# A change to a kernel

A Trainium2 kernel in raw Bass. Each change is traced through the code before it is run; then its result is given, and at the end why.

## The inputs

From the reference program:

~~~python
kernel_name = 'mk_conv_seq_d4_conv_nhwc768_r2_ee526c'
~~~

The reference program's inputs, by name, type and shape:

~~~text
x: float32 [2, 64, 64, 384]
L0_conv_w1: float32 [2, 8, 48, 48]
L0_conv_b1: float32 [2, 8, 48]
L0_conv_w2: float32 [2, 8, 48, 48]
L0_conv_b2: float32 [2, 8, 48]
L1_conv_ln1_g: float32 [384]
L1_conv_ln1_b: float32 [384]
L1_conv_ln2_g: float32 [384]
L1_conv_ln2_b: float32 [384]
L1_conv_w1: float32 [2, 8, 48, 48]
L1_conv_b1: float32 [2, 8, 48]
L1_conv_w2: float32 [2, 8, 48, 48]
L1_conv_b2: float32 [2, 8, 48]
L1_conv_mlp_w1: float32 [384, 1536]
L1_conv_mlp_b1: float32 [1536]
L1_conv_mlp_w2: float32 [1536, 384]
L1_conv_mlp_b2: float32 [384]
L2_conv_w1r: float32 [48, 48]
L2_conv_w1i: float32 [48, 48]
L2_conv_b1: float32 [48, 2]
L2_conv_w2r: float32 [48, 48]
L2_conv_w2i: float32 [48, 48]
L2_conv_b2: float32 [48, 2]
L3_conv_w1: float32 [8, 48, 48, 2]
L3_conv_b1: float32 [8, 48, 2]
L3_conv_w2: float32 [8, 48, 48, 2]
L3_conv_b2: float32 [8, 48, 2]
~~~

## The kernel

This version passes the check below. Parts that the changes do not touch are left out, as marked.

~~~python
from contextlib import ExitStack
import concourse.bass as bass
from concourse import mybir
ALU = mybir.AluOpType
ACT = mybir.ActivationFunctionType
F32 = mybir.dt.float32
F32R = mybir.dt.float32r
P = 128
BATCH, SIDE, CHANNELS = 2, 64, 384
BLOCKS, BLOCK = 8, 48
PAIR = 2 * BLOCK
PAIRS = CHANNELS // PAIR
ROWPAIRS = SIDE * SIDE // P
CHUNK = 4
CHUNKS = ROWPAIRS // CHUNK
HALF = SIDE // 2
HIDDEN = 4 * CHANNELS
KC, HC = CHANNELS // P, HIDDEN // P
TOKENS = 4 * P
TILES = BATCH * SIDE * SIDE // TOKENS
LAG = 2
WPART = 2 * CHANNELS
WPARTS = KC * HIDDEN // WPART
LAMBDA = 0.01
ONE_ROW = PAIR
ONE_GELU = 8.0
# ... lines 27 to 60 stand in the diff
        self.chain = chain_base
        self.n = len(self.groups)
        self.split = kh == SIDE
        self.skip = 0
# ... lines 65 to 69 left out
def first_of(i):
    return isinstance(i, int) and i == 0
# ... lines 72 to 74 left out
def make_layers():
    layers, base = [], 0
    for index, (kh, fwd, inv, act, shrink, norm) in enumerate([
            (SIDE, 1.0, 1.0 / (SIDE * SIDE), ACT.Relu, True, False),
            (HALF, 1.0 / SIDE, 1.0 / SIDE, ACT.Gelu, False, True),
            (SIDE, 1.0 / SIDE, 1.0 / SIDE, ACT.Relu, True, False),
            (SIDE, 1.0 / SIDE, 1.0 / SIDE, ACT.Relu, True, False)]):
        layers.append(Layer(index, kh, fwd, inv, act, shrink, norm, base))
# ... lines 83 to 86 left out
def build(nc, x, consts, spectral, ln1, lncol_in, cols, w1, w2, b2, out):
    layers = make_layers()
    with ExitStack() as ctx:
        def sb(name, shape):
            return ctx.enter_context(nc.sbuf_tensor(name, shape, F32))
        def sbr(name, shape):
            return ctx.enter_context(nc.sbuf_tensor(name, shape, F32R))
        def sem(name):
            return ctx.enter_context(nc.semaphore(name))
        after = [nc.dram_tensor(f"after_{n}", (BATCH, SIDE * SIDE, CHANNELS), F32).ap() for n in range(4)]
        layer_in = [x, after[0], after[2], after[3]]
        layer_out = [after[0], after[1], after[3], out]
        UNIT = ROWPAIRS * PAIR
        const = sb("const", [P, C_COLS])
# ... lines 101 to 103 left out
        colp = sb("colp", [P, HC + 2 * KC])
        stat = sb("stat", [P, 4, 6])
        mv = sb("mv", [P, BATCH * ROWPAIRS, 2])
        rstd = sb("rstd", [P, BATCH * ROWPAIRS])
        mv2 = sb("mv2", [P, 2, 4, 2])
        rstd2 = sb("rstd2", [P, 2, 4])
        power = sb("power", [P, 1])
        eps = sb("eps", [P, 1])
        counts = sb("counts", [P, 4])
        d6h, d6l = sbr("d6h", [P, P]), sbr("d6l", [P, P])
        w1h, w1l = sbr("w1h", [P, KC * HIDDEN]), sbr("w1l", [P, KC * HIDDEN])
        w2h, w2l = sbr("w2h", [P, KC * HIDDEN]), sbr("w2l", [P, KC * HIDDEN])
        with ExitStack() as scope:
            def sb(name, shape, dtype=F32):
                return scope.enter_context(nc.sbuf_tensor(name, shape, dtype))
            with nc.sbuf_tensor("wraw", [P, WPART], F32) as wraw, \
                    nc.sbuf_tensor("st", [P, BATCH * ROWPAIRS, PAIRS, 6], F32) as st:
                pass
            sb("early", [P, 2 * 4 * CHANNELS])
# ... lines 123 to 130 stand in the diff
            h = sb("h", [P, 2, 2, 2 * P])
            clamp = sb("clamp", [P, 4 * PAIR])
            u = sb("u", [P, 2, 2, 2 * PAIR])
            v = sb("v", [P, SIDE, 2, HALF])
            vth, vtl = sb("vth", [P, 2, CHUNK * PAIR], F32R), sb("vtl", [P, 2, CHUNK * PAIR], F32R)
            wstage = sb("wstage", [P, 2, W_COLS])
            w = sb("w", [P, 2, W_COLS])
            wh, wl = sb("wh", [P, 2, ROWS], F32R), sb("wl", [P, 2, ROWS], F32R)
            xs = (sb("xs0", [P, UNIT]), xs1)
        with ExitStack() as scope:
            def sb(name, shape, dtype=F32):
                return scope.enter_context(nc.sbuf_tensor(name, shape, dtype))
# ... lines 143 to 145 left out
            xh = sb("xh", [P, 2, 4, CHANNELS])
            om = sb("om", [P, 2, 4, CHANNELS])
            mt = sb("mt", [P, KC, TOKENS])
            mth, mtl = sb("mth", [P, 2, KC, TOKENS], F32R), sb("mtl", [P, 2, KC, TOKENS], F32R)
# ... lines 150 to 158 stand in the diff
        basis_high, basis_low = sem("basis_high"), sem("basis_low")
        x_loaded = [[sem(f"x_loaded{b}{part}") for part in range(PARTS)] for b in range(BATCH)]
        stored = [[sem(f"stored{b}{part}") for part in range(PARTS)] for b in range(BATCH)]
        w_loaded, w_ready = sem("w_loaded"), sem("w_ready")
        f1_done, t_done, f2_done, m1_done = sem("f1_done"), sem("t_done"), sem("f2_done"), sem("m1_done")
        m2_done, f5_done, tt_done, f6_done = sem("m2_done"), sem("f5_done"), sem("tt_done"), sem("f6_done")
        y_ready, z_ready, zf_ready, h_ready = sem("y_ready"), sem("z_ready"), sem("zf_ready"), sem("h_ready")
# ... lines 166 to 172 stand in the diff
        wpart_loaded, wpart_high, wpart_low = sem("wpart_loaded"), sem("wpart_high"), sem("wpart_low")
        m_loaded = [sem("m_loaded0"), sem("m_loaded1")]
        m_stored = [sem("m_stored0"), sem("m_stored1")]
        st2_done, mv2_ready, rs2_step, rstd2_ready = sem("st2_done"), sem("mv2_ready"), sem("rs2_step"), sem("rstd2_ready")
        xh_ready, skip_ready = sem("xh_ready"), sem("skip_ready")
        turned, mt_ready, mt_high, mt_low = sem("turned"), sem("mt_ready"), sem("mt_high"), sem("mt_low")
        mm1_done, g_ready, g_high, g_low = sem("mm1_done"), sem("g_ready"), sem("g_high"), sem("g_low")
        mm2_done, om_ready = sem("mm2_done"), sem("om_ready")
        def basis(col, width=P):
            return const[:, col:col + width]
# ... lines 183 to 185 left out
        ident = basis(C_ID)
# ... lines 187 to 197 left out
        def tile_view(a, n):
            return a.rearrange("b (n j p) c -> p (b n) j c", p=P, j=4)[:, bass.ds(n, 1)].rearrange("p o j c -> p (o j) c")
        block = ctx.enter_context(nc.Block())
        @block.sync
# ... lines 202 to 208 stand in the diff
                sp.dma_start(part_buffer(xs[b], part),
                             part_view(layer_in[L.index], b, i, part)).then_inc(x_loaded[b][part], 16)
            def spectral_layer(L, loaded, following):
                if not loaded:
                    for part in range(PARTS):
                        load_part(L, 0, 0, part)
                    sp.dma_start(const[:, C_D2:], consts[:, C_D2:]).then_inc(s_const, 16)
# ... lines 216 to 218 left out
                if L.index == 0:
                    split_loads(0)
                def body(i, last):
                    if not last or following:
                        sp.wait_ge(w_ready, W_STEPS * (PAIRS * L.index + 1) + i * W_STEPS)
                        load_weights(following if last else L, 0 if last else i + 1)
                    for b in range(BATCH):
                        if L.index == 1 and last and b == 1:
                            for part in range(PARTS):
                                sp.wait_ge(stored[0][part], 16 * PAIRS * (L.index + 1))
                            for r in range(2):
                                sp.dma_start(xm[:, r], tile_view(after[1], r)).then_inc(m_loaded[r], 16)
                        for part in range(PARTS):
                            sp.wait_ge(res_ready, CHUNKS * (L.units + b) + PART_CHUNKS * (part + 1) + i * (2 * CHUNKS))
# ... lines 233 to 236 left out
                            elif following:
                                sp.wait_ge(stored[b][part], 16 * (PAIRS * L.index + 1))
# ... lines 239 to 242 left out
            def split_loads(matrix):
                for m in range(WPARTS):
                    if matrix or m:
                        sp.wait_ge(wpart_low, matrix * WPARTS + m)
                    if matrix == 0:
                        src = w1[m // 2 * P:(m // 2 + 1) * P, m % 2 * WPART:(m % 2 + 1) * WPART]
                    else:
                        src = w2[2 * m * P:2 * (m + 1) * P, :].rearrange("(k p) n -> p k n", p=P)
                    dst = wraw[:, :] if matrix == 0 else wraw[:, :].rearrange("p (k n) -> p k n", k=2)
                    sp.dma_start(dst, src).then_inc(wpart_loaded, 16)
                if matrix:
                    sp.dma_start(lnrow[:, :, :], ln1.rearrange("a c -> (a c)").partition_broadcast(P)
                                 .rearrange("p (a c) -> p a c", a=2)).then_inc(s_wts, 16)
                    sp.dma_start(lncol[0:PAIR, :, :], lncol_in).then_inc(s_wts, 16)
                    sp.dma_start(colp[:, :], cols).then_inc(s_wts, 16)
            def token_mlp_moves():
                for part in range(PARTS):
                    sp.wait_ge(stored[1][part], 16 * PAIRS * 2)
                sp.dma_start(b2row[:, :], b2.partition_broadcast(P)).then_inc(s_wts, 16)
                def body(i, last):
                    for r in range(2):
                        if last and r == 1:
                            for n in range(2):
                                sp.wait_ge(m_stored[n], 16 * TILES // (2 * BATCH))
# ... lines 267 to 269 left out
                        sp.wait_ge(om_ready, 4 * (r + 1) + i * 8)
                        sp.dma_start(tile_view(after[2], 2 * i + r), om[:, r]).then_inc(m_stored[r], 16)
                        if not last:
                            sp.dma_start(xm[:, r], tile_view(after[1], 2 * i + (2 + r))).then_inc(m_loaded[r], 16)
                iterate(sp, TILES // 2, body)
                for r in range(2):
                    sp.wait_ge(m_stored[r], 16 * TILES // 2)
# ... lines 277 to 283 left out
            for b in range(BATCH):
                for part in range(PARTS):
                    sp.wait_ge(stored[b][part], 16 * PAIRS * 4)
        @block.tensor
        def _(pe):
            pe.wait_ge(s_first, 16)
            def f1(L, b, i, k):
                if L.norm:
                    pe.wait_ge(centred, CHUNKS * b + k + 1 + i * (2 * CHUNKS))
                    src = res[:, b]
                else:
                    if k % PART_CHUNKS == 0:
                        pe.wait_ge(x_loaded[b][k // PART_CHUNKS], 16 * (PAIRS * L.index + 1) + i * 16)
                    src = xs[b]
                if k >= 2:
                    pe.wait_ge(y_ready, CHUNKS * (L.units + b) + k - 1 + i * (2 * CHUNKS))
                for j in range(CHUNK):
                    r = CHUNK * k + j
                    mm = pe.matmul(ps[0:PAIR, F1_BANKS[k % 2], j * P:(j + 1) * P],
                                   src[:, r * PAIR:(r + 1) * PAIR], basis(C_D1), start=True, stop=True)
                mm.then_inc(f1_done, 1)
            def post(L, b, i, t, beside):
                base = CHUNKS * (L.units + b)
                if t == 0:
                    pe.wait_ge(v_ready, L.chain + (b + 1) * L.n + i * (2 * L.n))
                    if beside:
                        pe.wait_ge(y_ready, base + 2 * CHUNKS - 1 + i * (2 * CHUNKS))
                    elif L.norm:
                        pe.wait_ge(mt_ready, KC)
                def to_frequencies():
                    if t < CHUNKS:
                        for j in range(CHUNK):
                            r = 2 * (CHUNK * t + j)
                            mm = pe.transpose(ps[:, TT_BANKS[t], j * PAIR:(j + 1) * PAIR],
                                              v[0:PAIR, r:r + 2].rearrange("p a b c -> p (a b c)"),
                                              ident[0:PAIR, 0:PAIR])
                        mm.then_inc(tt_done, 1)
                def to_columns():
                    k = t - POST_SKEW
                    if k >= 0:
# ... lines 324 to 326 left out
                        for m, (d, data) in enumerate([(d6h, vth), (d6h, vtl), (d6l, vth)]):
                            mm = pe.matmul(ps[:, F6_BANKS[k % 2], 0:CHUNK * PAIR], d[:, :], data[:, k % 2, :],
                                           start=m == 0, stop=m == 2)
                        mm.then_inc(f6_done, 1)
                for part in (to_frequencies, to_columns) if t == POST_SKEW else (to_columns, to_frequencies):
                    part()
            def turn(r, i, k):
                if k == 0:
                    pe.wait_ge(xh_ready, 4 * (r + 1) + i * 8)
                if k >= 2:
                    pe.wait_ge(mt_ready, KC * r + k - 1 + i * (2 * KC))
                for j in range(4):
                    mm = pe.transpose(ps[:, TURN_BANKS[k % 2], j * P:(j + 1) * P],
                                      xh[:, r, j, k * P:(k + 1) * P], ident)
                mm.then_inc(turned, 1)
            def chain(L, b, i, before, after):
                done = L.chain + b * L.n
                step = 2 * L.n
                if before:
                    before_done = CHUNKS * (before[0].units + before[1] + 1)
# ... lines 347 to 353 stand in the diff
                            pe.wait_ge(res_ready, before_done + before[2] * (2 * CHUNKS))
                        if k >= 1:
                            pe.wait_ge(v_ready, done + k + i * step)
                        for half, pos, col, width, to, first, final in L.groups[k][4]:
                            mm = pe.matmul(ps[0:PAIR, F5_BANK, to:to + width],
# ... lines 359 to 365 stand in the diff
                            pe.wait_ge(res_ready, before_done - 1 + before[2] * (2 * CHUNKS))
                        npos = L.groups[k][2]
                        to = ps[:, M2_BANK, 0:npos * 2 * PAIR].rearrange("p (a q n c) -> p a q n c", a=2, q=npos, n=2)
                        for pos in range(npos):
                            for n in range(2):
                                mm = pe.matmul(to[:, :, pos, n], h[0:ROWS, k % 2, n, pos * P:(pos + 1) * P],
# ... lines 372 to 378 stand in the diff
                        else:
                            pe.wait_ge(zf_ready, done + k + 1 + i * step)
                        if k == 0 and b == 0:
                            pe.wait_ge(w_ready, W_STEPS * (PAIRS * L.index + 1) + i * W_STEPS)
                        width = L.groups[k][2] * P
                        for n in range(2):
# ... lines 385 to 413 stand in the diff
                            post(*before, p, True)
                    k = t
                    if k < L.n:
                        if k == 0:
                            if L.norm:
                                pe.wait_ge(shifted, b + 1 + i * 2)
                            else:
                                pe.wait_ge(y_ready, CHUNKS * (L.units + b + 1) + i * (2 * CHUNKS))
                        s0, slots = L.groups[k][0:2]
                        for j in range(slots):
                            mm = pe.transpose(ps[:, T_BANK, j * PAIR:(j + 1) * PAIR],
                                              y[0:PAIR, s0 + j].rearrange("p a b -> p (a b)"),
                                              ident[0:PAIR, 0:PAIR])
                        mm.then_inc(t_done, 1)
                    if before and t < len(POST_BESIDE):
                        for p in POST_BESIDE[t][1]:
                            post(*before, p, True)
# ... lines 431 to 438 stand in the diff
                        f1(L, 0, 0, k)
                    if L.index > 0:
                        pe.wait_ge(om_ready, 4 * TILES)
# ... lines 442 to 444 left out
                def body(i, last):
                    before = (previous, 1, PAIRS - 1) if first_of(i) else (L, 1, i - 1)
                    after = (L, 0, i + 1) if not last else (following, 0, 0)
                    chain(L, 0, i, before if before[0] else None, (L, 1, i))
                    chain(L, 1, i, (L, 0, i), after if after[0] else None)
# ... lines 450 to 453 left out
            def token_mlp():
                def first(r, i, n):
                    if n == 0:
                        pe.wait_ge(mt_low, KC * (r + 1) + i * (2 * KC))
                    if n >= 2:
                        pe.wait_ge(g_ready, HC * r + n - 1 + i * (2 * HC))
                    for k in range(KC):
                        at = slice(k * HIDDEN + n * P, k * HIDDEN + (n + 1) * P)
                        for m, (a, b) in enumerate([(w1h, mth), (w1h, mtl), (w1l, mth)]):
                            mm = pe.matmul(ps[:, MM1_BANKS[n % 2], :], a[:, at], b[:, r, k, :],
                                           start=k == 0 and m == 0, stop=k == KC - 1 and m == 2)
                    mm.then_inc(mm1_done, 1)
                def second(r, i, n):
# ... lines 467 to 469 left out
                    at = slice(n * CHANNELS, (n + 1) * CHANNELS)
                    for j in range(4):
                        part = slice(j * P, (j + 1) * P)
                        for m, (a, b) in enumerate([(gh, w2h), (gh, w2l), (gl, w2h)]):
                            mm = pe.matmul(ps[:, MM2_BANKS[j], 0:CHANNELS], a[:, n % 4, part], b[:, at],
                                           start=n == 0 and m == 0, stop=n == HC - 1 and m == 2)
                        if n == HC - 1:
                            mm.then_inc(mm2_done, 1)
                def tile(r, i, following):
                    for t in range(HC + LAG):
                        if t < HC:
                            first(r, i, t)
                        if 0 <= t - TURN_AT < KC and following:
                            turn(*following, t - TURN_AT)
# ... lines 484 to 496 left out
        def _(act):
            def f1(L, b, i, k):
                act.wait_ge(f1_done, CHUNKS * (L.units + b) + k + 1 + i * (2 * CHUNKS))
                r = 2 * CHUNK * k
# ... lines 501 to 507 stand in the diff
                act.activation(to, src, ACT.Identity, scale=gcol[0:PAIR, 0:1]).then_inc(y_ready, 1)
                if k == CHUNKS - 1:
                    act.wait_ge(y_ready, CHUNKS * (L.units + b + 1) + i * (2 * CHUNKS))
                    act.activation(y[0:PAIR, 0, 0, :], y[0:PAIR, 0, 0, :], ACT.Identity,
                                   bias=gcol[0:PAIR, 1:2]).then_inc(shifted, 1)
            def post(L, b, i, t):
                if t < CHUNKS:
# ... lines 515 to 517 left out
                    act.activation(vth[:, t % 2, :], ps[:, TT_BANKS[t], 0:CHUNK * PAIR],
                                   ACT.Copy).then_inc(vt_high, 1)
            def turn(r, i, k):
                act.wait_ge(turned, KC * r + k + 1 + i * (2 * KC))
                act.activation(mt[:, k, :], ps[:, TURN_BANKS[k % 2], :], ACT.Identity,
                               scale=colp[:, HC + k:HC + k + 1],
                               bias=colp[:, HC + KC + k:HC + KC + k + 1]).then_inc(mt_ready, 1)
            def chain(L, b, i, before, after):
                done = L.chain + b * L.n
                step = 2 * L.n
                if before:
# ... lines 529 to 542 stand in the diff
                        for n in range(2):
# ... lines 544 to 555 stand in the diff
                            post(*before, p)
                    k = t
                    if k < L.n:
                        act.wait_ge(t_done, done + k + 1 + i * step)
                        n = L.groups[k][1] * PAIR
                        act.activation(z[:, k % 2, 0:n], ps[:, T_BANK, 0:n], ACT.Copy).then_inc(z_ready, 1)
                    if before and t < len(POST_BESIDE):
                        for p in POST_BESIDE[t][1]:
                            post(*before, p)
# ... lines 565 to 574 stand in the diff
                        act.activation(wpart(w1h, w2h, n), wraw[:, :], ACT.Copy).then_inc(wpart_high, 1)
            def spectral_layer(L, previous, following):
                if not previous:
                    for k in range(CHUNKS):
                        f1(L, 0, 0, k)
                def body(i, last):
                    before = (previous, 1, PAIRS - 1) if first_of(i) else (L, 1, i - 1)
                    after = (L, 0, i + 1) if not last else (following, 0, 0)
                    chain(L, 0, i, before if before[0] else None, (L, 1, i))
                    chain(L, 1, i, (L, 0, i), after if after[0] else None)
# ... lines 585 to 588 left out
            def token_mlp():
                def first(r, i, n):
                    act.wait_ge(mm1_done, HC * r + n + 1 + i * (2 * HC))
                    wait_past(act, g_low, HC * r + n - 1 + i * (2 * HC))
                    act.activation(g[:, n % 2, :], ps[:, MM1_BANKS[n % 2], :], ACT.Gelu,
                                   bias=colp[:, n:n + 1]).then_inc(g_ready, 1)
                    act.wait_ge(g_ready, HC * r + n + 1 + i * (2 * HC))
                    act.activation(gh[:, n % 4, :], g[:, n % 2, :], ACT.Copy).then_inc(g_high, 1)
                def tile(r, i, following):
                    for t in range(HC):
                        first(r, i, t)
                        if 0 <= t - TURN_AT < KC and following:
                            turn(*following, t - TURN_AT)
# ... lines 602 to 606 left out
            spectral_layer(layers[0], None, layers[1])
            spectral_layer(layers[1], layers[0], None)
            token_mlp()
            spectral_layer(layers[2], None, layers[3])
# ... lines 611 to 616 stand in the diff
            dve.tensor_tensor(d6l[:, :], basis(C_D6), d6h[:, :], ALU.subtract).then_inc(basis_low, 1)
            def chain(L, b, i, before, last):
                done = L.chain + b * L.n
                step = 2 * L.n
                urgent = L.norm or last
                shrunk = done - L.skip
                if before:
# ... lines 624 to 630 stand in the diff
                        if L.shrink:
                            dve.tensor_scalar(clamp[:, 0:2 * n], ps[:, M2_BANK, 0:2 * n], LAMBDA, -LAMBDA,
                                              ALU.min, ALU.max).then_inc(clamped, 1)
                            dve.wait_ge(clamped, shrunk + k + 1 + i * step)
                        for half in range(2):
                            rows = slice(half * SIDE, (half + 1) * SIDE)
                            for ri in range(2):
                                at = slice(ri * n, (ri + 1) * n)
                                to = u[ri * SIDE:(ri + 1) * SIDE, k % 2, half, 0:n]
                                if L.shrink:
                                    ins = dve.tensor_tensor(to, ps[rows, M2_BANK, at], clamp[rows, at], ALU.subtract)
# ... lines 642 to 660 stand in the diff
                    if before and before[0].index == 0:
                        if urgent:
                            start = AGGREGATE_AT[L.index] - CHUNKS // 2 + 1
                            chunks = range(2 * (t - start), 2 * (t - start) + 2)
# ... lines 665 to 670 left out
            def beside(L, b, i, last, t):
                if L.index == 0 and first_of(i) and t in SPLIT_STEPS:
                    split(b * WPARTS + SPLIT_STEPS[t])
                if L.norm:
                    unit = (1, i) if b == 0 else None if last else (0, i + 1)
                else:
                    unit = (0, 0) if L.index == 0 and last and b == 1 else None
                if unit:
                    if first_of(unit[1]) and t == AGGREGATE_AT[L.index]:
                        aggregate(unit[0])
                    n = t - (L.n - 1)
                    if 0 <= n < CHUNKS // 2:
                        centre(*unit, 2 * n)
                        centre(*unit, 2 * n + 1)
# ... lines 685 to 691 stand in the diff
                dve.tensor_tensor(wpart(w1l, w2l, n), wraw[:, :], wpart(w1h, w2h, n),
                                  ALU.subtract).then_inc(wpart_low, 1)
            def aggregate(b):
                dve.wait_ge(st_done, (2 * PAIRS - 1 + b) * ROWPAIRS)
                for r in range(b * ROWPAIRS, (b + 1) * ROWPAIRS):
                    dve.bn_aggr(mv[:, r, :], st[:, r].rearrange("p a b -> p (a b)")).then_inc(mv_ready, 1)
            def centre(b, i, k):
# ... lines 699 to 702 left out
                if k == 0:
                    if first_of(i):
                        dve.wait_ge(mv_ready, (b + 1) * ROWPAIRS)
                        dve.wait_ge(rstd_ready, b + 1)
                for r in range(k * CHUNK, (k + 1) * CHUNK):
                    at, row = slice(r * PAIR, (r + 1) * PAIR), b * ROWPAIRS + r
                    ins = dve.tensor_scalar(res[:, b, at], xs[b][:, at], mv[:, row, 0:1], rstd[:, row:row + 1],
                                            ALU.subtract, ALU.mult)
                ins.then_inc(centred, 1)
            def post(L, b, i, t):
                base = CHUNKS * (L.units + b)
                k = t - POST_SKEW
                if k == 0:
                    if L.norm:
                        dve.wait_ge(sum_ready, b + 1 + i * 2)
                    else:
                        for part in range(PARTS):
                            dve.wait_ge(x_loaded[b][part], 16 * (PAIRS * L.index + 1) + i * 16)
                    if not L.norm and not (L.index == 0 and first_of(i)):
                        for part in range(PARTS):
                            dve.wait_ge(stored[b][part], 16 * PAIRS * L.index + i * 16)
                if k >= 0:
                    dve.wait_ge(f6_done, base + k + 1 + i * (2 * CHUNKS))
                    at = slice(k * CHUNK * PAIR, (k + 1) * CHUNK * PAIR)
                    dve.tensor_tensor(res[:, b, at], ps[:, F6_BANKS[k % 2], 0:CHUNK * PAIR], xs[b][:, at],
                                      ALU.add).then_inc(res_ready, 1)
                if t < CHUNKS:
                    dve.wait_ge(vt_high, base + t + 1 + i * (2 * CHUNKS))
                    dve.tensor_tensor(vtl[:, t % 2, :], ps[:, TT_BANKS[t], 0:CHUNK * PAIR], vth[:, t % 2, :],
                                      ALU.subtract).then_inc(vt_low, 1)
# ... lines 733 to 745 left out
            def normalise(r, i):
                dve.wait_ge(mv2_ready, 4 * (r + 1) + i * 8)
                dve.wait_ge(rstd2_ready, r + 1 + i * 2)
                for j in range(4):
                    dve.tensor_scalar(xh[:, r, j, :], xm[:, r, j, :], mv2[:, r, j, 0:1], rstd2[:, r, j:j + 1],
                                      ALU.subtract, ALU.mult).then_inc(xh_ready, 1)
            def split_input(r, i, k):
                dve.wait_ge(mt_ready, KC * r + k + 1 + i * (2 * KC))
                dve.tensor_copy(mth[:, r, k, :], mt[:, k, :]).then_inc(mt_high, 1)
                dve.wait_ge(mt_high, KC * r + k + 1 + i * (2 * KC))
                dve.tensor_tensor(mtl[:, r, k, :], mt[:, k, :], mth[:, r, k, :],
                                  ALU.subtract).then_inc(mt_low, 1)
# ... lines 758 to 768 left out
            def token_mlp():
                def split_hidden(r, i, n):
                    dve.wait_ge(g_high, HC * r + n + 1 + i * (2 * HC))
                    dve.tensor_tensor(gl[:, n % 4, :], g[:, n % 2, :], gh[:, n % 4, :],
                                      ALU.subtract).then_inc(g_low, 1)
# ... lines 774 to 783 left out
                def tile(r, i, following):
                    for t in range(HC):
                        split_hidden(r, i, t)
                        if following:
# ... lines 788 to 791 left out
                            if 0 <= t - TURN_AT < KC:
# ... lines 793 to 804 left out
        def _(pool):
            pool.memset(power[:, :], -0.5).then_inc(rs_step, 1)
            pool.memset(eps[:, :], LN_EPS).then_inc(rs_step, 1)
            pool.wait_ge(s_const, 16)
            def weights(L, i):
                pool.wait_ge(w_loaded, 16 * (PAIRS * L.index + 1) + i * 16)
# ... lines 811 to 836 stand in the diff
                pool.tensor_tensor(gcol[0:PAIR, :], lncol[0:PAIR, bass.ds(i, 1), :].rearrange("p o a -> p (o a)"),
                                   const[0:PAIR, C_SIGN + 3:C_SIGN + 5], ALU.mult).then_inc(gcol_ready, 1)
            def gain(b, i):
                rv = res[:, b, :].rearrange("p (r c) -> p r c", c=PAIR)
                gain = lnrow[:, 0:1, bass.ds(i * PAIR, PAIR)].to_broadcast([P, ROWPAIRS, PAIR])
                pool.wait_ge(f1_done, CHUNKS * (layers[1].units + b + 1) + i * (2 * CHUNKS))
                pool.tensor_tensor(rv, rv, gain, ALU.mult).then_inc(gained, 1)
            def residual(b, i):
                xv = xs[b][:, :].rearrange("p (r c) -> p r c", c=PAIR)
                rv = res[:, b, :].rearrange("p (r c) -> p r c", c=PAIR)
                shift = lnrow[:, 1:2, bass.ds(i * PAIR, PAIR)].to_broadcast([P, ROWPAIRS, PAIR])
# ... lines 848 to 851 left out
            def spectral_layer(L, previous, following):
                def body(i, last):
                    if L.norm:
                        gain(1, i)
                        residual(1, i)
                    if not last:
                        if L.norm:
# ... lines 859 to 876 left out
            def root(b):
                at = slice(b * ROWPAIRS, (b + 1) * ROWPAIRS)
                pool.wait_ge(mv_ready, (b + 1) * ROWPAIRS)
                pool.tensor_tensor(rstd[:, at], mv[:, at, 1], eps[:, :].to_broadcast([P, ROWPAIRS]), ALU.add).then_inc(rs_step, 1)
                pool.wait_ge(rs_step, 3 + b)
                pool.tensor_tensor(rstd[:, at], rstd[:, at], power[:, :].to_broadcast([P, ROWPAIRS]), ALU.pow).then_inc(rstd_ready, 1)
            def token_mlp():
                def root2(r, i):
                    pool.wait_ge(mv2_ready, 4 * (r + 1) + i * 8)
                    pool.tensor_tensor(rstd2[:, r, :], mv2[:, r, :, 1], eps[:, :].to_broadcast([P, 4]), ALU.add).then_inc(rs2_step, 1)
                    pool.wait_ge(rs2_step, r + 1 + i * 2)
                    pool.tensor_tensor(rstd2[:, r, :], rstd2[:, r, :], power[:, :].to_broadcast([P, 4]), ALU.pow).then_inc(rstd2_ready, 1)
# ... lines 889 to 900 left out
def host_constants():
    import numpy as np
    n, f = np.arange(SIDE), 2 * np.pi / SIDE
    half = np.arange(HALF)
    col = np.stack([np.cos(f * np.outer(n, half)), -np.sin(f * np.outer(n, half))], 1)
    col[:, 1, 0] = (-1.0) ** n
    d1 = np.kron(np.eye(2), col.reshape(SIDE, SIDE))
    inv = 2 * col.transpose(1, 2, 0)
    inv[:, 0] /= 2
    d6 = np.kron(np.eye(2), inv.reshape(SIDE, SIDE))
    c, s = np.cos(f * np.outer(n, n)), np.sin(f * np.outer(n, n))
    o = np.zeros((SIDE, SIDE))
    d2 = np.block([[c, -s], [s, c]])
    d2a, d2b = np.block([[c, -s], [o, o]]), np.block([[o, o], [c, -s]])
    d5 = np.block([[c, s], [-s, c]])
    d5a = np.block([[c, o], [-s, o]])
    def pair(first):
        m = np.zeros((2, 2, HALF, 2, 2 * SIDE))
# ... lines 919 to 937 stand in the diff
    t[:, ONE_ROW, BIAS] = one
    return t
def kernel(**inputs):
    import numpy as np
    import concourse.bacc as bacc
    from concourse.bass_utils import run_bass_kernel_spmd
    a = {k: np.asarray(t) for k, t in inputs.items()}
    def all_blocks(t):
        return np.broadcast_to(t, (BLOCKS,) + t.shape)
    spectral = np.stack([
# ... lines 948 to 955 left out
    arrays = {
        "x": a["x"].reshape(BATCH, SIDE * SIDE, CHANNELS),
# ... lines 958 to 974 left out
~~~

## The check

Each version is built for the chip and then run in the instruction-level simulator with its race detector on. The run must end, and the outputs must be finite and agree with the reference within bounds. A version can fail by a data race, a semaphore race, a deadlock, NaN or inf, wrong values, a read of memory that it has not written, or a refusal by the build. The simulator fills memory that was never written with NaN and refuses most reads of bytes that still belong to an earlier tile.

## Change 1, to the kernel above

~~~diff
--- before.py
+++ after.py
@@ -27,34 +27,35 @@
 LN_EPS = 1e-5
 (C_D1, C_ID, C_D2, C_D2A, C_D2B, C_D5, C_D6) = [P * n for n in range(7)]
 C_D5P, C_D5P0, C_SIGN = 7 * P, 9 * P, 11 * P
-C_COLS = C_SIGN + 5
+C_COLS = C_SIGN + 6
 ROWS = PAIR + 1
+MIX = SIDE + BLOCK
 SECOND, BIAS = ROWS, ROWS + PAIR
 W_COLS = BIAS + 1
 PARTS = 4
 PART_CHUNKS = CHUNKS // PARTS
 W_STEPS = 8
-STAGES = 6
+STAGES = 5
 POST_SKEW = 2
 POST_STEPS = CHUNKS + POST_SKEW
-POST_BESIDE = (((), (2,)), ((3,), (4, 5)), ((6,), (7,)), ((8, 9), ()))
-F1_BESIDE = ((0,), (1,), (2, 3), (4, 5, 6), (7,))
+POST_BESIDE = (((), (2, 3)), ((4,), (5, 6)), ((7,), (8, 9)))
+F1_BESIDE = ((0, 1), (2, 3), (4, 5, 6), (7,))
 class Layer:
     def __init__(self, index, kh, forward, inverse, act, shrink, norm, chain_base):
         self.index, self.kh = index, kh
         self.forward, self.inverse = forward, inverse
         self.act, self.shrink, self.norm = act, shrink, norm
         if kh == SIDE:
-            self.groups = [(0, 1, 1, [(0, SIDE, C_D2A, [0]), (SIDE, SIDE, C_D2B, [0])],
+            self.groups = [(0, 1, 1, [(0, C_D2A), (0, C_D2B)],
                             [(0, 0, C_D5, SIDE, 0, True, True), (1, 0, C_D5, SIDE, SIDE, True, True)])]
             for s in range(1, HALF, 4):
                 n = min(4, HALF - s)
-                self.groups.append((s, n, 2, [(0, SIDE, C_D2, [0, 2]), (SIDE, SIDE, C_D2, [1, min(3, n - 1)])],
+                self.groups.append((s, n, 2, [(j, C_D2) for j in range(n)],
                                     [(j % 2, j // 2, C_D5, P, j * P, True, True) for j in range(n)]))
         else:
             self.groups = []
             for s in range(0, HALF, 4):
-                rows = [(j * HALF, HALF, C_D2A if s + j == 0 else C_D2, [j]) for j in range(4)]
+                rows = [(j, C_D2A if s + j == 0 else C_D2) for j in range(4)]
                 items = [(j, 0, C_D5P0 if s + j == 0 else C_D5P, 2 * P, 2 * j * P, True, True) for j in range(2)]
                 self.groups.append((s, 4, 1, rows, items))
         self.units = index * 2 * PAIRS
@@ -123,8 +124,7 @@
             xs1 = sb("xs1", [P, UNIT])
             res = sb("res", [P, 2, UNIT])
             y = sb("y", [P, HALF, 2, SIDE])
-            z = sb("z", [P, 2, 4 * PAIR])
-            zs = sb("zs", [P, 2, 4 * PAIR])
+            z = sb("z", [P, 2, 4 * PAIR + SIDE - BLOCK])
             with nc.sbuf_tensor("zf", [P, 2, 2, 2 * P], F32) as zf:
                 pass
             zfh, zfl = sb("zfh", [P, 2, 2, 2 * P], F32R), sb("zfl", [P, 2, 2, 2 * P], F32R)
@@ -150,9 +150,9 @@
             gh = sb("gh", [P, 4, TOKENS], F32R)
             b2row = sb("b2row", [P, CHANNELS])
         ps = ctx.enter_context(nc.psum_tensor("ps", [P, 8, 512], F32))
-        T_BANK, F2_BANK, T2_BANK, M1_BANK, M2_BANK, F5_BANK = range(6)
+        T_BANK, F2_BANK, SPARE_BANK, M1_BANK, M2_BANK, F5_BANK = range(6)
         F1_BANKS = (6, 7)
-        TT_BANKS = (6, M1_BANK, 7, 6, M1_BANK, 7, 6, 7)
+        TT_BANKS = (6, SPARE_BANK, 7, 6, SPARE_BANK, 7, 6, 7)
         F6_BANKS = (M2_BANK, F5_BANK)
         TURN_BANKS, MM1_BANKS, MM2_BANKS = (6, 7), (4, 5), (0, 1, 2, 3)
         s_first, s_const, s_wts = sem("s_first"), sem("s_const"), sem("s_wts")
@@ -166,7 +166,7 @@
         zf_low = sem("zf_low")
         clamped, u_ready, v_ready = sem("clamped"), sem("u_ready"), sem("v_ready")
         vt_high, vt_low, res_ready = sem("vt_high"), sem("vt_low"), sem("res_ready")
-        t2_done, zs_ready = sem("t2_done"), sem("zs_ready")
+        z_padded = sem("z_padded")
         gcol_ready, shifted = sem("gcol_ready"), sem("shifted")
         centred, gained, ln_step, sum_ready = sem("centred"), sem("gained"), sem("ln_step"), sem("sum_ready")
         st_done, mv_ready, rs_step, rstd_ready = sem("st_done"), sem("mv_ready"), sem("rs_step"), sem("rstd_ready")
@@ -202,7 +202,7 @@
         def _(sp):
             sp.dma_start(const[:, 0:C_D2], consts[:, 0:C_D2]).then_inc(s_first, 16)
             def load_weights(L, i):
-                sp.dma_start(wstage[0:ROWS, :, :],
+                sp.dma_start(wstage[0:MIX, :, :],
                              spectral[L.index].rearrange("(g k) p n -> p g k n", k=2)[:, bass.ds(i, 1)]
                              .rearrange("p o k n -> p (o k) n")).then_inc(w_loaded, 16)
             def load_part(L, b, i, part):
@@ -347,7 +347,7 @@
                     for p in range(POST_SKEW):
                         post(*before, p, True)
                 for t in range(L.n + STAGES - 1):
-                    k = t - 5
+                    k = t - 4
                     if 0 <= k < L.n:
                         pe.wait_ge(u_ready, done + k + 1 + i * step)
                         if k == 0 and before:
@@ -359,7 +359,7 @@
                                            u[:, k % 2, half, pos * PAIR:(pos + 1) * PAIR],
                                            basis(col, width), start=first, stop=final)
                         mm.then_inc(f5_done, 1)
-                    k = t - 4
+                    k = t - 3
                     if 0 <= k < L.n:
                         pe.wait_ge(h_ready, 2 * (done + k + 1) + i * (2 * step))
                         if k == 0 and before:
@@ -372,7 +372,7 @@
                                                w[0:ROWS, n, SECOND:BIAS].rearrange("p (a c) -> p a c", a=2),
                                                start=True, stop=True)
                         mm.then_inc(m2_done, 1)
-                    k = t - 3
+                    k = t - 2
                     if 0 <= k < L.n:
                         if L.split:
                             pe.wait_ge(zf_low, done - L.skip + k + 1 + i * step)
@@ -385,29 +385,28 @@
                             to = ps[0:ROWS, M1_BANK, n * 2 * P:n * 2 * P + width]
                             parts = [(wh, zfh), (wh, zfl), (wl, zfh)] if L.split else [(w, zf)]
                             for m, (weight, data) in enumerate(parts):
-                                mm = pe.matmul(to, weight[0:PAIR, n, 0:ROWS], data[0:PAIR, k % 2, n, 0:width],
+                                mm = pe.matmul(to, weight[0:MIX, n, 0:ROWS], data[0:MIX, k % 2, n, 0:width],
                                                start=m == 0, stop=m == len(parts) - 1)
                         mm.then_inc(m1_done, 1)
-                    k = t - 2
-                    if 0 <= k < L.n:
-                        pe.wait_ge(zs_ready, done + k + 1 + i * step)
-                        for pos in range(L.groups[k][2]):
-                            for n in range(2):
-                                at, to = (2 * pos + n) * PAIR, (2 * n + pos) * P
-                                mm = pe.transpose(ps[0:PAIR, T2_BANK, to:to + P], zs[:, k % 2, at:at + PAIR], ident)
-                        mm.then_inc(t2_done, 1)
                     k = t - 1
                     if 0 <= k < L.n:
+                        if k == 0 and b == 0 and L.index == 0 and first_of(i):
+                            pe.wait_ge(z_padded, 1)
                         pe.wait_ge(z_ready, done + k + 1 + i * step)
-                        npos = L.groups[k][2]
-                        to = ps[:, F2_BANK, 0:npos * 2 * PAIR].rearrange("p (q n a c) -> p q n a c", q=npos, n=2, a=2)
-                        src = z[:, k % 2, :].rearrange("p (s n c) -> p s n c", n=2, c=BLOCK)
-                        for ri in range(2):
-                            for p0, rows, col, slots in L.groups[k][3]:
-                                stop = slots[-1] + 1
-                                by = slots[1] - slots[0] if len(slots) > 1 else 1
-                                mm = pe.matmul(to[p0:p0 + rows, :, :, ri], basis(col + ri * SIDE, rows),
-                                               src[:, slots[0]:stop:by], start=True, stop=True)
+                        if k >= 1:
+                            if L.split:
+                                pe.wait_ge(zf_low, done - L.skip + k + i * step)
+                            else:
+                                pe.wait_ge(zf_ready, done + k + i * step)
+                        rows = SIDE if L.split else HALF
+                        for n in range(2):
+                            for j, (slot, col) in enumerate(L.groups[k][3]):
+                                at = slot * PAIR + n * BLOCK
+                                src = z[:, k % 2, at:at + SIDE]
+                                to = n * 2 * P + j * rows
+                                for ri in range(2):
+                                    mm = pe.matmul(ps[ri * SIDE:(ri + 1) * SIDE, F2_BANK, to:to + rows], src,
+                                                   basis(col + ri * SIDE, rows), start=True, stop=True)
                         mm.then_inc(f2_done, 1)
                     if before and t < len(POST_BESIDE):
                         for p in POST_BESIDE[t][0]:
@@ -431,8 +430,8 @@
                     if after and t >= L.n:
                         for p in F1_BESIDE[t - L.n]:
                             f1(*after, p)
-                    if L.norm and not after and 0 <= t - L.n - 2 < KC:
-                        turn(0, 0, t - L.n - 2)
+                    if L.norm and not after and 0 <= t - L.n - 1 < KC:
+                        turn(0, 0, t - L.n - 1)
             def spectral_layer(L, previous, following):
                 if not previous:
                     for k in range(CHUNKS):
@@ -501,7 +500,7 @@
                 to = y[0:PAIR].rearrange("p k a r -> p r a k")[:, r:r + 2 * CHUNK]
                 src = ps[0:PAIR, F1_BANKS[k % 2], :].rearrange("p (r a k) -> p r a k", a=2, k=HALF)
                 if not L.norm:
-                    act.activation(to, src, ACT.Copy).then_inc(y_ready, 1)
+                    act.activation(to, src, ACT.Copy, scale=L.forward).then_inc(y_ready, 1)
                     return
                 if k == 0 and b == 0:
                     act.wait_ge(gcol_ready, 1 + i)
@@ -529,14 +528,14 @@
                     for p in range(POST_SKEW):
                         post(*before, p)
                 for t in range(L.n + STAGES - 1):
-                    k = t - 5
+                    k = t - 4
                     if 0 <= k < L.n:
                         act.wait_ge(f5_done, done + k + 1 + i * step)
                         s0, slots = L.groups[k][0:2]
                         act.activation(v[0:PAIR].rearrange("p r a k -> p k a r")[:, s0:s0 + slots],
                                        ps[0:PAIR, F5_BANK, 0:slots * P].rearrange("p (k a r) -> p k a r", a=2, r=SIDE),
                                        ACT.Copy, scale=L.inverse).then_inc(v_ready, 1)
-                    k = t - 3
+                    k = t - 2
                     if 0 <= k < L.n:
                         act.wait_ge(m1_done, done + k + 1 + i * step)
                         width = L.groups[k][2] * P
@@ -544,12 +543,12 @@
                             act.activation(h[0:ROWS, k % 2, n, 0:width],
                                            ps[0:ROWS, M1_BANK, n * 2 * P:n * 2 * P + width],
                                            L.act, bias=w[0:ROWS, n, BIAS:W_COLS]).then_inc(h_ready, 1)
-                    k = t - 2
+                    k = t - 1
                     if 0 <= k < L.n:
-                        act.wait_ge(t2_done, done + k + 1 + i * step)
+                        act.wait_ge(f2_done, done + k + 1 + i * step)
                         width = L.groups[k][2] * P
-                        act.activation((zfh if L.split else zf)[0:PAIR, k % 2, :, 0:width],
-                                       ps[0:PAIR, T2_BANK, :].rearrange("p (n m) -> p n m", n=2)[:, :, 0:width],
+                        act.activation((zfh if L.split else zf)[0:MIX, k % 2, :, 0:width],
+                                       ps[0:MIX, F2_BANK, :].rearrange("p (n m) -> p n m", n=2)[:, :, 0:width],
                                        ACT.Copy).then_inc(zf_ready, 1)
                     if before and t < len(POST_BESIDE):
                         for p in POST_BESIDE[t][0]:
@@ -565,10 +564,10 @@
                     if after and t >= L.n:
                         for p in F1_BESIDE[t - L.n]:
                             f1(*after, p)
-                    if L.norm and not after and 0 <= t - L.n - 2 < KC:
-                        if t == L.n + 2:
+                    if L.norm and not after and 0 <= t - L.n - 1 < KC:
+                        if t == L.n + 1:
                             act.wait_ge(s_wts, 48)
-                        turn(0, 0, t - L.n - 2)
+                        turn(0, 0, t - L.n - 1)
                     if L.index == 0 and first_of(i) and t in SPLIT_STEPS:
                         n = b * WPARTS + SPLIT_STEPS[t]
                         act.wait_ge(wpart_loaded, 16 * (n + 1))
@@ -611,6 +610,7 @@
             spectral_layer(layers[3], layers[2], None)
         @block.vector
         def _(dve):
+            dve.memset(z[:, :, :], 0.0).then_inc(z_padded, 1)
             dve.wait_ge(s_const, 16)
             dve.tensor_copy(d6h[:, :], basis(C_D6)).then_inc(basis_high, 1)
             dve.wait_ge(basis_high, 1)
@@ -624,7 +624,7 @@
                     for p in range(POST_SKEW):
                         post(*before, p)
                 for t in range(L.n + STAGES - 1):
-                    k = t - 4
+                    k = t - 3
                     if 0 <= k < L.n:
                         dve.wait_ge(m2_done, done + k + 1 + i * step)
                         n = L.groups[k][2] * PAIR
@@ -642,19 +642,13 @@
                                 else:
                                     ins = dve.tensor_copy(to, ps[rows, M2_BANK, at])
                         ins.then_inc(u_ready, 1)
-                    k = t - 2
+                    k = t - 1
                     if 0 <= k < L.n and L.split:
                         dve.wait_ge(zf_ready, done + k + 1 + i * step)
                         width = L.groups[k][2] * P
-                        dve.tensor_tensor(zfl[0:PAIR, k % 2, :, 0:width],
-                                          ps[0:PAIR, T2_BANK, :].rearrange("p (n m) -> p n m", n=2)[:, :, 0:width],
-                                          zfh[0:PAIR, k % 2, :, 0:width], ALU.subtract).then_inc(zf_low, 1)
-                    k = t - 1
-                    if 0 <= k < L.n:
-                        dve.wait_ge(f2_done, done + k + 1 + i * step)
-                        n = L.groups[k][2] * 2 * PAIR
-                        dve.tensor_scalar(zs[:, k % 2, 0:n], ps[:, F2_BANK, 0:n],
-                                          L.forward, None, ALU.mult).then_inc(zs_ready, 1)
+                        dve.tensor_tensor(zfl[0:MIX, k % 2, :, 0:width],
+                                          ps[0:MIX, F2_BANK, :].rearrange("p (n m) -> p n m", n=2)[:, :, 0:width],
+                                          zfh[0:MIX, k % 2, :, 0:width], ALU.subtract).then_inc(zf_low, 1)
                     if before and t < len(POST_BESIDE):
                         for p in POST_BESIDE[t][0] + POST_BESIDE[t][1]:
                             post(*before, p)
@@ -685,7 +679,7 @@
                 elif L.norm:
                     if t == L.n - 1:
                         statistics(0, 0)
-                    if t == L.n + 1:
+                    if t == L.n:
                         normalise(0, 0)
             def split(n):
                 dve.wait_ge(wpart_high, n + 1)
@@ -811,26 +805,26 @@
                 wait_past(pool, m2_done, L.chain + i * (2 * L.n))
                 real = C_SIGN + (1 if L.act == ACT.Gelu else 0)
                 imag = SECOND + BLOCK
-                src, to = wstage[0:ROWS], w[0:ROWS]
+                src, to = wstage[0:MIX], w[0:MIX]
                 pool.tensor_tensor(to[:, :, 0:BLOCK], src[:, :, 0:BLOCK],
-                                   const[0:ROWS, C_SIGN:C_SIGN + 1].unsqueeze(1).to_broadcast([ROWS, 2, BLOCK]),
+                                   const[0:MIX, C_SIGN + 5:C_SIGN + 6].unsqueeze(1).to_broadcast([MIX, 2, BLOCK]),
                                    ALU.mult).then_inc(w_ready, 1)
                 pool.tensor_copy(to[:, :, BLOCK:ROWS], src[:, :, BLOCK:ROWS]).then_inc(w_ready, 1)
-                pool.tensor_scalar(to[:, :, SECOND:imag], src[:, :, SECOND:imag], const[0:ROWS, real:real + 1], None,
+                pool.tensor_scalar(to[:, :, SECOND:imag], src[:, :, SECOND:imag], const[0:MIX, real:real + 1], None,
                                    ALU.mult).then_inc(w_ready, 1)
                 if L.act == ACT.Gelu:
                     pool.tensor_scalar(to[:, :, imag:BIAS], src[:, :, imag:BIAS],
-                                       const[0:ROWS, C_SIGN + 2:C_SIGN + 3], None, ALU.mult).then_inc(w_ready, 1)
+                                       const[0:MIX, C_SIGN + 2:C_SIGN + 3], None, ALU.mult).then_inc(w_ready, 1)
                 else:
                     pool.tensor_copy(to[:, :, imag:BIAS], src[:, :, imag:BIAS]).then_inc(w_ready, 1)
                 pool.tensor_copy(to[:, :, BIAS:], src[:, :, BIAS:]).then_inc(w_ready, 1)
-                high = wh[0:PAIR]
-                pool.tensor_tensor(high[:, :, 0:BLOCK], src[0:PAIR, :, 0:BLOCK],
-                                   const[0:PAIR, C_SIGN:C_SIGN + 1].unsqueeze(1).to_broadcast([PAIR, 2, BLOCK]),
+                high = wh[0:MIX]
+                pool.tensor_tensor(high[:, :, 0:BLOCK], src[0:MIX, :, 0:BLOCK],
+                                   const[0:MIX, C_SIGN + 5:C_SIGN + 6].unsqueeze(1).to_broadcast([MIX, 2, BLOCK]),
                                    ALU.mult).then_inc(w_ready, 1)
-                pool.tensor_copy(high[:, :, BLOCK:ROWS], src[0:PAIR, :, BLOCK:ROWS]).then_inc(w_ready, 1)
+                pool.tensor_copy(high[:, :, BLOCK:ROWS], src[0:MIX, :, BLOCK:ROWS]).then_inc(w_ready, 1)
                 pool.wait_ge(w_ready, W_STEPS * (PAIRS * L.index + 1) - 1 + i * W_STEPS)
-                pool.tensor_tensor(wl[0:PAIR], to[0:PAIR, :, 0:ROWS], high, ALU.subtract).then_inc(w_ready, 1)
+                pool.tensor_tensor(wl[0:MIX], to[0:MIX, :, 0:ROWS], high, ALU.subtract).then_inc(w_ready, 1)
             def norm_columns(i):
                 if not first_of(i):
                     pool.wait_ge(shifted, i * 2)
@@ -919,19 +913,20 @@
         for slot, d in enumerate((first, d5)):
             m[:, slot, :, slot, :] = d.reshape(2, SIDE, 2 * SIDE)[:, :HALF]
         return m.reshape(P, 4 * SIDE)
-    sign = np.ones((P, 5))
+    sign = np.ones((P, 6))
     sign[BLOCK:PAIR, 0:2] = -1
     sign[ONE_ROW, 1:3] = 1 / ONE_GELU
-    sign[:, 4] = SIDE
+    sign[:, 3] = 1 / SIDE
+    sign[SIDE:SIDE + BLOCK, 5] = -1
     return np.concatenate([d1, np.eye(P), d2, d2a, d2b, d5, d6, pair(d5), pair(d5a), sign],
                           1).astype(np.float32)
 def pack_spectral(w1, b1, w2, b2, one):
     import numpy as np
-    t = np.zeros((BLOCKS, ROWS, W_COLS), np.float32)
+    t = np.zeros((BLOCKS, MIX, W_COLS), np.float32)
     for row in range(2):
         rows = slice(row * BLOCK, (row + 1) * BLOCK)
         for to in range(2):
-            t[:, rows, to * BLOCK:(to + 1) * BLOCK] = w1[row ^ to]
+            t[:, row * SIDE:row * SIDE + BLOCK, to * BLOCK:(to + 1) * BLOCK] = w1[row ^ to]
             t[:, rows, SECOND + to * BLOCK:SECOND + (to + 1) * BLOCK] = w2[row ^ to]
         t[:, ONE_ROW, SECOND + row * BLOCK:SECOND + (row + 1) * BLOCK] = b2[row]
         t[:, rows, BIAS] = b1[row]
~~~

### Trace

1. The diff, in order.
 - Constants: `C_COLS` grows by one, `MIX` = 112, `STAGES` goes 6 to 5, `POST_BESIDE` has 3 entries and `F1_BESIDE` 4. Group rows become (slot, basis) pairs.
 - SBUF: `z` widens to 4*96+16 = 400 columns per slot; `zs` is removed.
 - PSUM: `T2_BANK` becomes `SPARE_BANK` (2); `TT_BANKS` uses it instead of `M1_BANK`.
 - Semaphores: `t2_done` and `zs_ready` go; `z_padded` arrives.
 - sp: `wstage[0:MIX]`.
 - PE: stages shift; the second transpose goes; F2 is now `z` stationary against the basis, into `F2_BANK`; M1 contracts over 112 rows.
 - ACT: f1 is scaled by `L.forward`; zfh/zf is read from `F2_BANK` at k = t-1; the turn moves by one step.
 - DVE: an opening `memset` of `z`; `zfl` comes from `F2_BANK`; the `zs` stage goes.
 - Pool: 112-row operands and sign column 5. Host: sign and packing.

2. Does the new F2 stay in bounds? `at = slot * PAIR + n * BLOCK`, at most 3*96+48 = 336, and 336+64 = 400, the exact width. The output column `to = n*256 + j*64` is at most 448, and 448+64 = 512, one bank. Partitions are 0..63 and 64..127, from aligned starts. For HALF layers rows = 32, j = 3 gives 96..127, so width 128 is filled. The bounds hold.

3. Is the mathematics right? The output is z^T D, so channels 0..47 land on rows 0..47 (real) and 64..111 (imaginary); rows 48..63 carry the neighbouring block. Packing puts w1 at `row * SIDE`, leaving columns 0..95 of rows 48..63 zero, so finite neighbours add nothing. Column 5 negates rows 64..111, the imaginary ones. `sign[:, 3] = 1 / SIDE` supplies the norm layer's forward factor, while `sign[:, 4]` = 1 leaves the shift, formerly 64 times 1/64, unchanged. The values agree.

4. Is anything read unwritten? Group 0 writes 96 columns of slot 0 and reads up to 48+64 = 112; the memset supplies the tail. The last 64-side group has n = 3 and width 256, so columns 192..255 of each half come from the preceding group, which wrote four slots. Those bytes are finite and their results unused. Column 5 of the sign block lies inside `const[:, C_D2:]`, loaded before Pool's `s_const` wait.

5. Are `F2_BANK` accesses ordered? F2 of k waits for `zf_low` at count k (or `zf_ready`), so ACT's and DVE's reads of group k-1 are complete. Across chains, M1 of the last group has already waited for that group's `zf_low`, and PE runs in program order. With k = 0 of the next chain issued later on PE, the bank is free. The `zfh` slot for k is rewritten only after `f2_done` for k, which PE issues after M1 of k-2. This closes.

6. Do the compressed side schedules deadlock or collide? Post steps 0,1 are in the prologue, then 2..9 by t = 2 on all three engines. M2 starts at t = 3, waiting `before_done - 1`; F5 at t = 4 waits `before_done`. F6 step 6 is the last in bank 4 and step 7 the last in bank 5, so the counts match. `F1_BESIDE[t - L.n]` runs over 0..3, as t ends at L.n+3. The `turn` steps, at t-L.n-1 = 0..2, fit KC = 3. No cycle appears.

7. Who else touches `z` while the new memset runs? DVE: `dve.memset(z[:, :, :], 0.0).then_inc(z_padded, 1)`, both slots, all 128 partitions. The only printed wait on it is PE's: `if k == 0 and b == 0 and L.index == 0 and first_of(i): pe.wait_ge(z_padded, 1)`, in the F2 stage, k = t-1, hence at t = 1. The writer of `z` is ACT: `act.wait_ge(t_done, done + k + 1 + i * step)` then `act.activation(z[:, k % 2, 0:n], ...)`. Is ACT's write for k = 0 ordered after the memset?

8. Following the first trip: i = 0, b = 0, before = None. At t = 0, PE skips F2 (k = -1), waits `y_ready` >= 8, transposes group 0 and raises `t_done` to 1. No `z_padded` wait has been reached. `y_ready` comes from ACT's f1, which waits `f1_done`; PE's f1 waits `s_first`, `x_loaded` and `y_ready`. All those are DMA, PE or ACT events; none comes from DVE. ACT then waits `t_done` >= 1 and writes `z[:, 0, 0:96]`. The memset writes the same bytes from another engine.

9. Does a later wait cover it? PE at t = 1 waits `z_padded`, but that orders PE's read and the later transposes. Slot 1 is covered: the transposes for k = 1 follow that wait in PE order, so `t_done` = 2 implies the memset is done. For slot 0, k = 0, no printed line covers it. DVE's following waits come after the memset, not before it, and ACT's `SPLIT_STEPS` wait on `wpart_loaded` follows the `z` write within a step. The Trainium skill's architecture page states that engines run in parallel and synchronise only through semaphores, so a DVE write and an ACT write with no chain are unordered. In practice the memset at kernel start probably ends before the x load and eight f1 chunks, so values would likely be right; but nothing printed enforces it. A few lines before the ACT calls are left out, and the verdict does not rest on them.

10. Are the Pool changes sound? `w_ready` still counts 8 steps, `wl` still waits for seven, and the partitions start at 0. These close.

11. Weighing: values, banks and counts close. The one open place is the write-write pair on `z[:, 0, 0:96]`, DVE memset against ACT copy of group 0, with no edge in the printed lines; if the edge is missing, the pair is open on every schedule, since that does not depend on timing. A race detector should report it at the first chain; the forecast is a data race.

Verdict before the run: it fails with a data race (chance of passing: 12 in 100).

### Result

The version read memory that it had not written, or went out of bounds.

~~~text
RuntimeError: Attempt to read data for sbuf tensor z (id: 31) accessed memory that's potentially conflicting with
  - mth (line 142, 
~~~

## Trying a fix

The message refuses a read of `z` whose bytes now belong to `mth`; line 142 is the second scope's `sb`, which allocated `mth`, and the text is cut there. `z` and `mth` share space across scopes. The change's single `memset` precedes layer 0; the token MLP then writes `mth`. In layer 2, group 0 rewrites 96 columns of a slot, but F2's n = 1 operand spans 48 to 111. Columns 96 to 111 still hold `mth`; columns 384 to 399 would follow. Step 4 overlooked this. The pad needs zeroing again after the MLP's last reads, which `om_ready` marks. Steps 7 to 9 also hold: ACT's first write lacks the memset edge. PE's wait therefore moves before the transpose, so `t_done` carries it to ACT, for both memsets.

~~~diff
--- before.py
+++ after.py
@@ -391,6 +391,4 @@
                     k = t - 1
                     if 0 <= k < L.n:
-                        if k == 0 and b == 0 and L.index == 0 and first_of(i):
-                            pe.wait_ge(z_padded, 1)
                         pe.wait_ge(z_ready, done + k + 1 + i * step)
                         if k >= 1:
@@ -415,4 +413,6 @@
                     if k < L.n:
                         if k == 0:
+                            if b == 0 and L.index in (0, 2) and first_of(i):
+                                pe.wait_ge(z_padded, 1 + L.index // 2)
                             if L.norm:
                                 pe.wait_ge(shifted, b + 1 + i * 2)
@@ -620,4 +620,7 @@
                 step = 2 * L.n
                 urgent = L.norm or last
+                if L.index == 2 and b == 0 and first_of(i):
+                    dve.wait_ge(om_ready, 4 * TILES)
+                    dve.memset(z[:, :, :], 0.0).then_inc(z_padded, 1)
                 shrunk = done - L.skip
                 if before:
~~~

The second memset takes all of `z` back after `om_ready` reaches 64, which follows the last MLP matmuls. PE waits for count 1 or 2 before group 0's transpose, so ACT's write and every F2 read follow the memset. No SBUF is added. The new wait closes no cycle, since PE already waits for the same `om_ready` count. The risk is the left-out DVE layer loop, which likely peels its first trip as PE's does, or a later fault hidden so far. Chance of passing: 80 in 100.

The patched version passed the check.

The run confirms that the patched kernel passes; it was not run on a chip. The second `memset` cures the refused read by making all of `z` freshly written before layer 2, though only columns 96 to 111 of slot 0 and 384 to 399 of both slots needed it. Given up: PE's first transpose in layer 2 now waits for DVE's memset. The moved wait was not tested alone. "ACT's first write lacks the memset edge" overstates: no printed edge exists. The try guessed at the left-out DVE loop and at what `om_ready` marks, whose increments are left out.

## Why change 1 failed

A fill holds only while its bytes stay with the buffer: by the check's rules, most reads of bytes of another tile are refused. Before the change F2 read only slots that ACT had just written, so sharing was safe.

Likely only the checker objects: the stale columns reach rows 48 to 63 and 112 to 127; M1 stops at row 111, the former meet zero weights, and MLP data is finite. Not run on a chip.

The trace in hindsight. Step 4 went wrong: "the memset supplies the tail". It found the right read, up to column 112 in group 0, but assumed that one memset at kernel start holds for all four layers, and did not follow the buffer past the MLP. Step 11's "the one open place" is false for the same reason. Step 2 checked the same padding for bounds only.

Steps 7 to 9 found no printed edge between DVE's memset and ACT's first write of `z[:, 0, 0:96]`, and that holds. Step 9 is wrong that the verdict does not rest on the lines left out before the ACT calls, since an edge there would order the pair. Step 11 forecast a data race there, but the run ended with the refused read instead. The patched version adds a printed edge for that pair and the second memset together.

Step 3's argument that the neighbour columns meet zero weights holds, but it concerns values, not who owns the bytes.

To carry over. When a change makes a read wider than its writes and relies on a one-time fill, check that the buffer keeps its bytes for every later pass, especially when another scope's tensors reuse that space in between.
